# A change to a kernel

A Trainium2 kernel in raw Bass. Each change is traced through the code before it is run; then its result is given, and at the end why.

## The inputs

From the reference program:

~~~python
kernel_name = 'mk_vit_tower_d1_tok_img768_r4_37714f'
~~~

The reference program's inputs, by name, type and shape:

~~~text
x: float32 [64, 3, 112, 112]
L0_tok_ln1_g: float32 [3840]
L0_tok_ln1_b: float32 [3840]
L0_tok_w1: float32 [3840, 192]
L0_tok_b1: float32 [192]
L0_tok_ln2_g: float32 [960]
L0_tok_ln2_b: float32 [960]
L0_tok_w2: float32 [960, 192]
L0_tok_b2: float32 [192]
L0_attn_ln_g: float32 [192]
L0_attn_ln_b: float32 [192]
L0_attn_qw: float32 [192, 192]
L0_attn_qb: float32 [192]
L0_attn_kw: float32 [192, 192]
L0_attn_kb: float32 [192]
L0_attn_vw: float32 [192, 192]
L0_attn_vb: float32 [192]
L0_attn_inw: float32 [576, 192]
L0_attn_inb: float32 [576]
L0_attn_mow: float32 [192, 192]
L0_attn_mob: float32 [192]
L0_attn_ow: float32 [192, 192]
L0_attn_ob: float32 [192]
L0_ffn_norm1_w: float32 [192]
L0_ffn_norm1_b: float32 [192]
L0_ffn_qkv_w: float32 [576, 192]
L0_ffn_qkv_b: float32 [576]
L0_ffn_proj_w: float32 [192, 192]
L0_ffn_proj_b: float32 [192]
L0_ffn_norm2_w: float32 [192]
L0_ffn_norm2_b: float32 [192]
L0_ffn_w_gate: float32 [192, 8]
L0_ffn_W1: float32 [8, 192, 768]
L0_ffn_b1: float32 [8, 768]
L0_ffn_W2: float32 [8, 768, 192]
L0_ffn_b2: float32 [8, 192]
~~~

## The kernel

This version passes the check below. Parts that the changes do not touch are left out, as marked.

~~~python
from contextlib import ExitStack
import concourse.bass as bass
from concourse import mybir
F32 = mybir.dt.float32
BF16 = mybir.dt.bfloat16
I32 = mybir.dt.int32
U32 = mybir.dt.uint32
ALU = mybir.AluOpType
ACT = mybir.ActivationFunctionType
X = mybir.AxisListType.X
P = 128
B = 64
G = 7
T = G * G
D = 192
H2 = D // 2
EPS = 1e-5
CELL = 16
NC = 8
CH = 3
KC = CELL * CELL * CH // P
PATCH = 5 * CELL * CELL * CH
WAVE = PATCH // 4
NA = 7 * B
NB = 6 * B
WH = 6
WHD = D // WH
NWT = 11
POS = 66
FRONT = 0
STAT = 34
AH = 12
AHD = D // AH
NP = B // 2
E = 8
HID = 768
HC = HID // P
LOW = D - P
W1C = HID + HID // 2
ROWS = 128
NT = (2 * B * T + E * (ROWS - 1)) // ROWS
R = B * T + ROWS
DX = D + 1
NROW = E * R + ROWS
FAR = 1 << 20
TT = (T + 1) // 2
UNIT_AT = [(1, 2, 16), (2, 1, 16), (3, 0, 32)]
C_ID = 0
C_MK = C_ID + P
C_INV = C_MK + 10
C_SIX = C_INV + 4
C_KM = C_SIX + 2
C_NH = C_KM + 6
C_EPS = C_NH + 2
C_EI = C_EPS + 2
C_VAL = C_EI + E
C_ER = C_VAL + 2
C_J = C_ER + E
C_L8 = C_J + NT
C_TRI = C_L8 + E * E
C_ROW = C_TRI + P
C_SW = C_ROW + 2 * NP
C_SC = C_SW + 6 * STAT
NCONST = C_SC + 2
def run_slots(eng, n, depth, slot, unroll=2):
    def at(t, k, u, full):
        def item(lag):
            if not full and not 0 <= t - lag < n:
                return None
            return (t - lag, (u - lag) % unroll, k + (u - lag) // unroll)
        return item
    first = -(-(depth - 1) // unroll)
    last = n // unroll
# ... lines 74 to 80 left out
class Windows:
    def __init__(self, nc, ctx, sb, sem, A, const, ones, xnT, wqkv, colg, mowT, owT, hall, base_d, h2_d, pe1, pt1, pp, s):
        self.A = A
        self.nc, self.const, self.xnT, self.wqkv, self.colg, self.mowT, self.owT = nc, const, xnT, wqkv, colg, mowT, owT
        self.hall, self.base_d, self.h2_d, self.pe1, self.pt1, self.pp, self.s = hall, base_d, h2_d, pe1, pt1, pp, s
# ... lines 86 to 105 left out
    def gpsimd(self, pool):
        nc, xnT, stg = self.nc, self.xnT, self.stg
        pool.wait_ge(self.s["xh_out"], 24)
        def stage(i, u):
            if not (isinstance(i, int) and i < 2):
                pool.wait_ge(self.stg_used, i - 1)
            for h in range(2):
                src = xnT[:, h, bass.ds(FRONT + 6 * i, 6), :].rearrange("p (w s) b -> p s w b", s=3)
                last = nc.gpsimd.tensor_copy(stg[0:H2, u, h].rearrange("p s (w b) -> p s w b", w=2), src)
            last.then_inc(self.stg_set, 1)
        stage(1, 1)
        pool.wait_ge(self.pooled, 1)
        def add_up(i):
            pool.wait_ge(self.o_T, i)
            pool.wait_ge(self.w_pv, i + 1)
            nc.gpsimd.tensor_tensor(self.ob[:], self.pv[:, :, 0], self.pv[:, :, 1], ALU.add)
            pool.drain()
            nc.gpsimd.tensor_tensor(self.ob[:], self.ob[:], self.pv[:, :, 2], ALU.add).then_inc(self.w_o, 1)
# ... lines 124 to 131 left out
        def mix(item):
            i, u, _ = item(0)
            if u % 2 == 0:
                pool.wait_ge(self.mix_mm, i + 1)
                pool.wait_ge(self.acc_set, i + 1)
                nc.gpsimd.tensor_copy(self.st3[0:H2, u], self.accT[:, :, bass.ds(2 * i, 2), :].rearrange("p h t b -> p h (t b)")).then_inc(self.st3_set[0], 1)
        run_slots(pool, TT, 1, mix, 4)
    def tensor(self, pe):
        nc, mm = self.nc, self.nc.tensor.matmul
        pe1, pt1, pp, stg = self.pe1, self.pt1, self.pp, self.stg
        ident = self.const[:, C_ID:C_ID + P]
        pe.wait_ge(self.ones_row, 1)
        pe.wait_ge(self.stg0_set, 1)
        def qkv(i, u, s):
            if isinstance(i, int) and i == 0 and s < 2:
                pe.wait_ge(self.s["tok_free"], 26 + 2 * s)
            else:
                pe.wait_ge(self.qkv_out, 3 * i + s - 1)
            b = 2 * ((u + s) % 2)
            for n in range(2):
                mm(pe1[:, b + n, 0:288], stg[0:H2, u, 0, s], self.wqkv[0:H2, 0, n * 288:(n + 1) * 288], start=True, stop=False)
                last = mm(pe1[:, b + n, 0:288], stg[:, u, 1, s], self.wqkv[:, 1, n * 288:(n + 1) * 288], start=False, stop=True)
            last.then_inc(self.qkv_mm, 1)
            if s == 2:
                pe.drain().then_inc(self.stg_used, 1)
        def slot(item):
# ... lines 158 to 174 left out
            if c:
                i, u, _ = c
                pe.wait_ge(self.s["ow_ld"], 48)
                pe.wait_ge(self.o_out, i + 1)
                pe.wait_ge(self.so_out, i)
# ... lines 180 to 185 left out
        def mix(item):
            i, u, h = item(0)
            pe.wait_ge(self.st3_set[u % 2], 2 * h + u // 2 + 1)
            pe.wait_ge(self.h2_set, i + 1)
            mm(pe1[:, u, 0:D], self.st3[0:H2, u, 0], self.owT[0:H2, 0], start=True, stop=False)
            mm(pe1[:, u, 0:D], self.st3[:, u, 1], self.owT[:, 1], start=False, stop=True).then_inc(self.mix_mm, 1)
        run_slots(pe, TT, 1, mix, 4)
    def scalar(self, act):
        nc = self.nc
        pe1, pt1, pp, gall, colg = self.pe1, self.pt1, self.pp, self.gall, self.colg
        def gelus(parts):
            act.drain()
            for a, b in parts:
                part = gall[:, :, a:b].rearrange("p h t b -> p h (t b)")
                nc.scalar.activation(part, part, ACT.Gelu).then_inc(self.gelu_set, 1)
        act.wait_ge(self.s["tok_mm"], 25)
        for h in range(2):
            src = self.xnT[:, h, FRONT:FRONT + 6, :].rearrange("p (w s) b -> p s w b", s=3)
            last = nc.scalar.activation(self.stg[0:H2, 0, h].rearrange("p s (w b) -> p s w b", w=2), src, ACT.Copy)
        last.then_inc(self.stg0_set, 1)
        def qkv(i, u, s):
            if s == 0 and not (isinstance(i, int) and i < 2):
                act.wait_ge(self.qkv_free, i - 1)
            act.wait_ge(self.qkv_mm, 3 * i + s + 1)
            b = 2 * ((u + s) % 2)
            nc.scalar.activation(self.qkv[:, u, s].rearrange("p (n f) -> p n f", n=2), pe1[:, b:b + 2, 0:288], ACT.Copy).then_inc(self.qkv_out, 1)
        def slot(item):
            a, b, c = item(0), item(1), item(2)
            if a:
                qkv(*a[:2], 0)
            if a:
                qkv(*a[:2], 1)
            if b:
                i, u, _ = b
                act.wait_ge(self.w_sc, i + 1)
                nc.scalar.activation(self.ex[:], self.sc[:], ACT.Exp, scale=WHD ** -0.5).then_inc(self.w_ex, 1)
            if c:
                i, u, _ = c
                act.wait_ge(self.o_T, i + 1)
                nc.scalar.activation(self.oT[:], pt1[0:H2, :, 0:3 * P], ACT.Copy).then_inc(self.o_out, 1)
                if not a and not b:
                    gelus(((0, 16), (16, 32), (32, 48)))
            if a:
                qkv(*a[:2], 2)
            if c:
                i, u, _ = c
                act.wait_ge(self.so_mm, i + 1)
                for m in range(2):
                    dst = gall[:, m, bass.ds(6 * i, 6), :].rearrange("p (w s) b -> p s w b", s=3)
                    last = nc.scalar.activation(dst, pp[0:H2, m, 0:3 * P].rearrange("p (s w b) -> p s w b", s=3, w=2),
                                                ACT.Identity, bias=colg[:, m, 2:3])
                last.then_inc(self.so_out, 1)
        run_slots(act, NWT, 3, slot)
        gelus(((48, 66),))
        def mix(item):
            i, u, _ = item(0)
            if u % 2 == 1:
                act.wait_ge(self.mix_mm, i + 1)
                act.wait_ge(self.acc_set, i + 1)
                nc.scalar.activation(self.st3[0:H2, u], self.accT[:, :, bass.ds(2 * i, 2), :].rearrange("p h t b -> p h (t b)"), ACT.Copy).then_inc(self.st3_set[1], 1)
        run_slots(act, TT, 1, mix, 4)
    def set_ones_row(self, dve):
        self.nc.vector.memset(self.stg[H2:H2 + 1, :, 1].rearrange("p u s n -> p u (s n)"), 1.0).then_inc(self.ones_row, 1)
# ... lines 249 to 313 left out
        def mix(item):
            i, u, _ = item(0)
            dve.wait_ge(self.mix_mm, i + 5)
            row = self.hall[:, bass.ds(i, 1), :].rearrange("p o d -> p (o d)")
            v.tensor_tensor(row, row, self.pe1[:, u, 0:D], ALU.add).then_inc(self.h2_set, 1)
# ... lines 319 to 322 left out
        for dst, src in ((self.mowT[:], self.A["mowT"]), (self.owT[0:H2], self.A["owT"]), (self.owT[H2:H2 + 1, 1, :], self.A["ob"])):
# ... lines 324 to 335 left out
class Heads:
    def __init__(self, nc, ctx, sb, sem, A, const, ones, colg, x2, kbd, hall, h2_d, xs_d, yy_d, out, pe1, pt1, pp, s):
        self.nc, self.A, self.const, self.ones, self.colg, self.x2, self.kbd, self.hall = nc, A, const, ones, colg, x2, kbd, hall
        self.h2_d, self.xs_d, self.yy_d, self.out = h2_d, xs_d, yy_d, out
        self.pe1, self.pt1, self.pp, self.s = pe1, pt1, pp, s
# ... lines 341 to 369 left out
        self.idx = sb("idx", [P, 2], to=own)
# ... lines 371 to 375 left out
        self.dst = sb("dst", [P, 2, 2], I32, to=own)
# ... lines 377 to 406 left out
    def zero_tails(self, eng, experts):
        for e in experts:
            at = eng.value_load(self.meta[0:1, 2, e:e + 1], min_val=0, max_val=E * R - ROWS)
            eng.dma_start(self.xs_d[bass.ds(at, ROWS)], self.zero[:]).then_inc(self.zero_st, 16)
# ... lines 411 to 476 left out
        nc, v, st, const, hall, x2 = self.nc, self.nc.vector, self.st, self.const, self.hall, self.x2
        pe1, pp = self.pe1, self.pp
# ... lines 479 to 497 left out
        def row(t, i):
            return t[:, bass.ds(i, 1), :].rearrange("p o d -> p (o d)")
# ... lines 500 to 657 left out
        nc, f, pe1, pt1, pp, colg = self.nc, self.nc.scalar.activation, self.pe1, self.pt1, self.pp, self.colg
# ... lines 659 to 702 left out
        def expert(item):
            if not (b := item(1)):
                return
            i, u, h = b
            act.wait_ge(self.e_T, i + 3)
            f(self.xsT[:], pt1[:, u, 0:2 * ROWS].rearrange("p (h n) -> p h n", h=2), ACT.Copy).then_inc(self.e_xT, 1)
        def hidden(item):
            if not (b := item(2)):
                return
            i, u, h = b
            act.wait_ge(self.e_wc, i + 1)
            act.wait_ge(self.y_free, i + 1)
            act.wait_ge(self.e_h, i + 1)
            for c in range(HC):
                last = f(self.hT[:, u, c], pe1[:, 2 * u + c % 2, (c // 2) * ROWS:(c // 2 + 1) * ROWS], ACT.Gelu, bias=self.b1[:, u, c:c + 1])
                if c % 3 == 2:
                    last.then_inc(self.e_g, 1)
        def both(item):
            hidden(item)
            expert(item)
# ... lines 723 to 730 left out
        nc, mm, T_, pe1, pt1, pp = self.nc, self.nc.tensor.matmul, self.nc.tensor.transpose, self.pe1, self.pt1, self.pp
        ident, const = self.const[:, C_ID:C_ID + P], self.const
# ... lines 733 to 812 left out
                def chunk(n):
                    return pe1[:, 2 * u + n % 2, (n // 2) * ROWS:(n // 2 + 1) * ROWS]
# ... lines 815 to 835 left out
    def load_weights(self, sp):
        A = self.A
        for dst, src in ((self.wqk[0:H2], A["qkvT"]), (self.wqk[H2:H2 + 1, 1], A["qkvb"]), (self.wproj[0:H2], A["projT"]),
                         (self.wproj[H2:H2 + 1, 1], A["projb"]), (self.wgate[:], A["wgate"]), (self.n2[:, 0], A["n2"][0:1].to_broadcast([P, D])),
                         (self.n2[:, 1], A["n2"][1:2].to_broadcast([P, D]))):
            sp.dma_start(dst, src).then_inc(self.hw_ld, 16)
    def sync(self, sp):
        A, hall = self.A, self.hall
        sp.wait_ge(self.s["h2_st"], 160)
        starts = (0, NP // 16, NP // 4, NP // 2, NP)
        for g in range(4):
# ... lines 847 to 854 left out
        for dst, src in ((self.w1s[:], A["W1"].rearrange("e p f -> p e f")), (self.w2s[:], A["W2"].rearrange("e p c d -> p e (c d)")),
                         (self.b1s[:], A["b1"].rearrange("e p c -> p e c")),
                         (self.b2s[:].rearrange("p e d -> p (e d)"), A["b2"].rearrange("e d -> (e d)").unsqueeze(0).to_broadcast([P, E * D]))):
# ... lines 858 to 864 left out
        def slot(item):
            i, u, h = item(0)
            at = sp.value_load(self.meta[0:1, 1, bass.ds(i, 1)], min_val=0, max_val=E * R)
            sp.wait_ge(self.e_T, i + 1)
            sp.wait_ge(self.xs_used, i + 1)
            sp.dma_start(self.xs[:, u], self.xs_d[bass.ds(at, ROWS)]).then_inc(self.e_w[u], 16)
# ... lines 871 to 874 left out
        def load(n):
            for q in range(2):
                src = self.yy_d.rearrange("(i q t k) d -> q t i k d", q=2, t=B, k=2)[q, 0:T, 4 * n:4 * n + 4]
                sp.dma_start(self.yl[q * B:q * B + T, n % 4], src).then_inc(self.y_ld[n % 4], 16)
# ... lines 879 to 888 left out
def build(nc, A, out, stop=99):
    ctx = ExitStack()
    with ctx:
        def sem(name):
            return ctx.enter_context(nc.semaphore(name))
        def ps(name, shape):
            return ctx.enter_context(nc.psum_tensor(name, shape, F32))
        def sb(name, shape, dt=F32, to=None):
            return (to or ctx).enter_context(nc.sbuf_tensor(name, shape, dt))
        def dram(name, shape, dt=F32):
            return nc.dram_tensor(name, shape, dt, kind="Internal").ap()
# ... lines 900 to 903 left out
        const = sb("const", [P, NCONST])
        ones = sb("ones", [P, P])
        ident = const[:, C_ID:C_ID + P]
        wqkv = sb("wqkv", [H2 + 1, 2, 3 * D])
        colg = sb("colg", [H2, 2, 5])
# ... lines 909 to 914 left out
        wm = sb("wm", [P, 4, KC, D + 1], to=e1)
# ... lines 916 to 921 left out
        raw = sb("raw", [P, 8 * NA + 8 * NB], to=e1)
        sqs = sb("sqs", [P, 2, 2, NA], to=e1)
# ... lines 924 to 929 left out
        e0 = ExitStack()
        w1 = sb("w1", [P, 5, KC, D], to=e0)
        w2 = sb("w2", [P, 8, D], to=e0)
        gb = sb("gb", [P, 2, 38], to=e0)
        trow = sb("trow", [1, 2, D], to=e0)
        inw = sb("inw", [H2, 2, 3, D], to=e0)
        qkw = sb("qkw", [H2, 2, 3, D + 1], to=e0)
        inb = sb("inb", [H2 + 1, 3 * D], to=e0)
        cw1 = xm[:, 1, 0, :, 0:D]
        cw2 = xm[:, 1, 1, 0:2, 0:D]
        sums = xm[0:2, 1, 1, 2:4, 0:D]
        e0.close()
        wv = sb("wv", [P, 2, 2 * NA + 2 * NB], to=e1)
        wsq = sb("wsq", [P, 2, 2 * NA + 2 * NB], to=e1)
        wv6 = sb("wv6", [P, 6 * P], to=e1)
        wsq6 = sb("wsq6", [P, 6 * P], to=e1)
        sqt = sb("sqt", [P, KC * NA], to=e1)
        e1.close()
        pe1 = ps("pe1", [P, 4, 512])
        pt1 = ps("pt1", [P, 2, 512])
        pp = ps("pp", [P, 2, 512])
        c_ld, gb_ld, w_ld, w_ld2 = sem("c_ld"), sem("gb_ld"), sem("w_ld"), sem("w_ld2")
        w1_ld = [sem(f"w1_ld{n}") for n in range(5)]
        ones_set = sem("ones_set")
        wm_set, sum_mm, sums_set, bias_mm = sem("wm_set"), sem("sum_mm"), sem("sums_set"), sem("bias_mm")
        fold_mm, fold_out = sem("fold_mm"), sem("fold_out")
        x_ld = [sem("x_ld0"), sem("x_ld1"), sem("x_ld6")]
        raw_ld = sem("raw_ld")
        wave_set, wsq_set, sq_half, sq_free, sqs_set = sem("wave_set"), sem("wsq_set"), sem("sq_half"), sem("sq_free"), sem("sqs_set")
        tok_mm, tok_free = sem("tok_mm"), sem("tok_free")
        xh_set, xh_T, xh_out = sem("xh_set"), sem("xh_T"), sem("xh_out")
# ... lines 961 to 963 left out
        stat_mm, stat_out, rs_set = sem("stat_mm"), sem("stat_out"), sem("rs_set")
        bs_st = [sem(f"bs_st{n}") for n in range(4)]
        NTOK = 25
        s = {"xh_out": xh_out, "tok_mm": tok_mm, "tok_free": tok_free, "ow_ld": sem("ow_ld"), "base_ld": sem("base_ld"), "h2_st": sem("h2_st")}
        hall = sb("hall", [P, NP, D])
        mowT = sb("mowT", [H2, 2, D])
        owT = sb("owT", [H2 + 1, 2, D])
        wins = Windows(nc, ctx, sb, sem, A, const, ones, xnT, wqkv, colg, mowT, owT, hall, base_d, h2_d, pe1, pt1, pp, s) if stop >= 2 else None
        heads = Heads(nc, ctx, sb, sem, A, const, ones, colg, x2, kbd, hall, h2_d, xs_d, yy_d, out, pe1, pt1, pp, s) if stop >= 4 else None
        block = ctx.enter_context(nc.Block())
        def tile_of(r, pos):
            if pos == 3:
                return "last", 6, 14 * r + 6, 7
            i, j = (0, pos) if pos < 3 else (1, pos - 4)
            return i, 2 * j, 14 * r + 7 * i + 2 * j, 1
        eps_col = const[:, C_EPS:C_EPS + 1]
        def minus_half(n):
            return const[:, C_NH:C_NH + n]
        def back(r, pos, lag):
            if pos >= lag:
                return r, pos - lag
            return None if isinstance(r, int) and r == 0 else (r - 1, pos + 7 - lag)
        def number(tile):
            return 7 * tile[0] + tile[1]
        def is_last(tile):
            return isinstance(tile[0], int) and tile == (3, 3)
        def tiles(eng, slot, lags):
            for pos in range(7):
                slot(lambda lag, pos=pos: back(0, pos, lag))
            with eng.Fori(1, 3) as r:
                for pos in range(7):
                    slot(lambda lag, pos=pos, r=r: back(r, pos, lag))
            for pos in range(4 + lags):
                def at(lag, pos=pos):
                    tile = back(3, pos, lag)
                    return tile if tile[0] < 3 or tile[1] < 4 else None
                slot(at)
        @block.sync
        def _(sp):
            sp.dma_start(const[:], A["consts"]).then_inc(c_ld, 16)
            sp.dma_start(gb[:], A["gb"]).then_inc(gb_ld, 16)
            for s in (4, 0, 1, 2, 3):
                sp.dma_start(w1[:, s], A["w1"][:, s]).then_inc(w1_ld[s], 16)
            for dst, src in ((w2[:], A["w2"]), (trow[:], A["tok_b"])):
                sp.dma_start(dst, src).then_inc(w_ld, 16)
            for dst, src in ((inw[:], A["inw"]), (qkw[:], A["qkw"]), (inb[H2:H2 + 1, :], A["inb"]),
                             (colg[:], A["cols"])):
                sp.dma_start(dst, src).then_inc(w_ld2, 16)
            def load_x(i, b):
                if b < 2:
                    sp.dma_start(xm[:, b].rearrange("p a c n -> p a (c n)"), A["xm"][bass.ds(i, 2)].rearrange("a p f -> p a f")).then_inc(x_ld[b], 16)
                else:
                    sp.dma_start(x6[:].rearrange("p a c n -> p (a c n)"), A["x6"][bass.ds(i, 1)].rearrange("a p f -> p (a f)")).then_inc(x_ld[2], 16)
            def load_raw(i, b):
                if b < 2:
                    for src, f0, f1 in (("xwa", 0, 8 * NA), ("xwb", 8 * NA, 8 * NA + 8 * NB)):
                        sp.dma_start(raw[:, f0:f1].rearrange("p (a f) -> p a f", a=2), A[src][bass.ds(i, 2)].rearrange("a p f -> p a f")).then_inc(raw_ld, 16)
                else:
                    for f0, f1 in ((0, 2048), (2048, 3072)):
                        sp.dma_start(raw[:, f0:f1], A["xw6"][bass.ds(i, 1), :, f0:f1].rearrange("a p f -> p (a f)")).then_inc(raw_ld, 16)
            load_x(0, 0)
            load_raw(0, 0)
            sp.wait_ge(wave_set, 1)
            load_raw(0, 2)
            load_x(0, 2)
            def pair(r):
                sp.wait_ge(wave_set, 3 * r + 2)
                load_raw(2 * r + 1, 1)
                sp.wait_ge(tok_mm, 7 * r)
                load_x(2 * r + 1, 1)
                sp.wait_ge(wave_set, 3 * r + 3)
                load_raw(2 * r + 2, 0)
                sp.wait_ge(tok_mm, 7 * r + 3)
                load_x(2 * r + 2, 0)
                sp.wait_ge(tok_mm, 7 * r + 4)
                load_x(r + 1, 2)
                sp.wait_ge(wave_set, 3 * r + 4)
                load_raw(r + 1, 2)
            with sp.Fori(0, 3) as r:
                pair(r)
            sp.wait_ge(bs_set, 25)
            sp.dma_start(base_d[T - 1:T + 1].rearrange("t b d -> (t b) d"), bs[:, 3]).then_inc(bs_st[3], 16)
            if wins:
                wins.sync(sp, bs_st, heads)
# ... lines 1048 to 1053 left out
        def _(act):
            def squares(u, b, loads, a):
                act.wait_ge(x_ld[b], loads)
                act.wait_ge(sq_free, 2 * u + a + 1)
                src = xm[:, b, a].rearrange("p c n -> p (c n)") if b < 2 else x6[:, 2 * a:2 * a + 2].rearrange("p q c n -> p (q c n)")
                nc.scalar.activation(sqt[:, 0:src.shape[1]], src, ACT.Square).then_inc(sq_half, 1)
                if a == 1:
                    act.wait_ge(wave_set, u + 1)
                    nc.scalar.activation(wsq[:, b] if b < 2 else wsq6[:], wv[:, b] if b < 2 else wv6[:], ACT.Square).then_inc(wsq_set, 1)
            def store(tile):
                _, _, t0, dt = tile_of(*tile)
                k = tile[1] % 4
                if dt == 1:
                    act.dma_start(base_d[bass.ds(t0, 2)].rearrange("t b d -> (t b) d"), bs[:, k]).then_inc(bs_st[k], 16)
                else:
                    for q in range(2):
                        act.dma_start(base_d[bass.ds(t0 + q * dt, 1)].rearrange("t b d -> (t b) d"),
                                      bs[q * B:(q + 1) * B, k]).then_inc(bs_st[k], 16)
            def put_T(tile):
                n = number(tile)
                _, _, t0, dt = tile_of(*tile)
                act.wait_ge(xh_T, n + 1)
                for h in range(2):
                    src = pt1[0:H2, tile[1] % 2, h * P:(h + 1) * P].rearrange("p (t b) -> p t b", t=2)
                    for q in range(1 if dt == 1 else 2):
                        dst = xnT[:, h, bass.ds(FRONT + t0 + q * dt, 3 - dt if dt == 1 else 1), :]
                        last = nc.scalar.activation(dst, src if dt == 1 else src[:, q:q + 1, :], ACT.Identity,
                                                    bias=colg[:, h, 1:2], scale=colg[:, h, 0:1])
                last.then_inc(xh_out, 1)
            def stats(idx, b):
                act.wait_ge(stat_mm, idx + 1)
                nc.scalar.activation(rs[0:STAT, b], pp[0:STAT, 0, 0:NB], ACT.Copy)
                nc.scalar.activation(rs[B:B + STAT, b], pp[0:STAT, 0, B:NA], ACT.Copy).then_inc(stat_out, 1)
            act.wait_ge(wm_set, 1)
            act.wait_ge(fold_out, 1)
            act.wait_ge(rs_set, 1)
            squares(0, 0, 16, 0)
            squares(0, 0, 16, 1)
            squares(1, 2, 16, 0)
            def slot(at):
# ... lines 1094 to 1109 left out
                if (tile := at(2)):
                    n, k = number(tile), tile[1] % 4
                    act.wait_ge(bs_set, n + 1)
                    if not is_last(tile):
                        nc.scalar.activation(xh[:, k], xh[:, k], ACT.Copy, scale=st1[:, k, 11:12]).then_inc(xh_set, 1)
                        store(tile)
                if (tile := at(3)) and not is_last(tile):
                    put_T(tile)
            tiles(act, slot, 3)
            if wins:
                wins.scalar(act)
            if heads:
                heads.scalar(act)
        @block.gpsimd
        def _(pool):
            nc.gpsimd.memset(ones[:], 1.0).then_inc(ones_set, 1)
            nc.gpsimd.memset(rs[:], 0.0).then_inc(rs_set, 1)
            def add_squares(u, b, a):
# ... lines 1128 to 1140 left out
                if a == 1:
                    pool.drain().then_inc(sqs_set, 1)
            def root(n, k):
                pool.wait_ge(var_set, n + 1)
                nc.gpsimd.tensor_tensor(st1[:, k, 12:14], st1[:, k, 4:6], minus_half(2), ALU.pow).then_inc(var_r, 1)
# ... lines 1146 to 1163 left out
            def slot(at):
                if (tile := at(0)):
                    r, pos = tile
                    if isinstance(r, int) and r == 3:
                        if pos == 0:
                            pool.wait_ge(tok_mm, 18)
                            add_squares(10, 2, 0)
                            add_squares(10, 2, 1)
                    elif pos < 6:
                        u, b, _ = UNIT_AT[pos // 2]
                        pool.wait_ge(tok_mm, 7 * r + (0, 0, 3)[pos // 2])
                        add_squares(3 * r + u, b, pos % 2)
                    root(number(tile), pos % 4)
# ... lines 1177 to 1184 left out
        def _(dve):
            v = nc.vector
            v.memset(st1[0:1, 1, 14:15], 0.0).then_inc(tok_free, 3)
            dve.wait_ge(c_ld, 16)
            dve.wait_ge(gb_ld, 16)
# ... lines 1190 to 1195 left out
                dve.drain()
                v.scalar_tensor_tensor(wm[:, q, :, 0:D], cw1, const[:, C_MK + q:C_MK + q + 1], wm[:, q, :, 0:D], ALU.mult, ALU.add)
                v.tensor_scalar(wm[:, q, :, D:D + 1], const[:, C_MK + q:C_MK + q + 1].unsqueeze(1).to_broadcast([P, KC, 1]), 1.0, None, ALU.add)
            dve.wait_ge(w_ld, 16 * 2)
            v.tensor_tensor(cw2, w2[:, 6:8], gb[:, 0, 36:38].unsqueeze(2).to_broadcast([P, 2, D]), ALU.mult)
            v.tensor_tensor(ww[:, :, 0:D], w2[:, 0:6], gb[:, 0, 30:36].unsqueeze(2).to_broadcast([P, 6, D]), ALU.mult)
            dve.drain()
            for q in range(6):
                v.scalar_tensor_tensor(ww[:, q, 0:D], cw2[:, q // 4], const[:, C_MK + 4 + q:C_MK + 5 + q], ww[:, q, 0:D], ALU.mult, ALU.add)
            v.tensor_scalar(ww[:, :, D:D + 1], const[:, C_MK + 4:C_MK + 10].unsqueeze(2), 1.0, None, ALU.add)
            dve.drain().then_inc(wm_set, 1)
            dve.wait_ge(sum_mm, 1)
            v.tensor_copy(sums[:, 0], pp[0:2, 0, 0:D])
            v.tensor_copy(sums[:, 1], pp[0:2, 1, 0:D])
            dve.drain().then_inc(sums_set, 1)
            dve.wait_ge(fold_mm, 1)
            dve.wait_ge(w_ld2, 16 * 4)
            for h in range(2):
                v.tensor_copy(wqkv[0:H2, h, 0:2 * D], pe1[0:H2, 2 * h, 0:2 * D])
                v.tensor_copy(wqkv[0:H2, h, 2 * D:3 * D], pe1[0:H2, 2 * h + 1, 0:D])
            v.tensor_tensor(wqkv[H2:H2 + 1, 1, 0:2 * D], pt1[H2:H2 + 1, 0, 0:2 * D], inb[H2:H2 + 1, 0:2 * D], ALU.add)
            v.tensor_tensor(wqkv[H2:H2 + 1, 1, 2 * D:3 * D], pt1[H2:H2 + 1, 1, 0:D], inb[H2:H2 + 1, 2 * D:3 * D], ALU.add)
            dve.wait_ge(bias_mm, 1)
            v.tensor_copy(cb[:], pp[:, 0, 256:256 + D])
            v.tensor_copy(s1b[:], pp[:, 1, 0:D])
            v.tensor_copy(s2b[:], pp[:, 1, 256:256 + D])
            dve.drain().then_inc(fold_out, 1)
            def waves(u, b):
                dve.wait_ge(raw_ld, 32 * u + 32)
                parts = ((2, NA), (2, NB)) if b < 2 else ((4, P), (2, P))
                f0 = w0 = 0
                for rows, n in parts:
                    src = raw[:, f0:f0 + 4 * rows * n].rearrange("p (a k n) -> p a k n", a=rows, k=4)
                    w = (wv[:, b] if b < 2 else wv6[:])[:, w0:w0 + rows * n].rearrange("p (a n) -> p a n", a=rows)
                    v.tensor_tensor(w, src[:, :, 1], src[:, :, 2], ALU.add)
                    dve.drain()
                    v.tensor_tensor(w, w, src[:, :, 3], ALU.add)
                    dve.drain()
                    v.scalar_tensor_tensor(w, src[:, :, 0], 3.0, w, ALU.mult, ALU.subtract)
                    f0, w0 = f0 + 4 * rows * n, w0 + rows * n
                dve.drain().then_inc(wave_set, 1)
            def slot(at):
                t0, t1, t2 = at(0), at(1), at(2)
                if t0:
# ... lines 1240 to 1243 left out
                    elif pos in (0, 2, 4):
                        u, b, _ = UNIT_AT[pos // 2]
                        dve.wait_ge(tok_mm, 7 * r + (0, 0, 3)[pos // 2])
                        waves(3 * r + u, b)
                    st, y = st1[:, pos % 4], pe1[:, pos % 4]
# ... lines 1249 to 1258 left out
                if t2:
# ... lines 1260 to 1263 left out
                    if older:
                        dve.wait_ge(xh_T, number(older) + 1)
                    v.tensor_scalar(xh[:, k2], h2, s2[:, 8:9], s2[:, 10:11], ALU.subtract, ALU.mult)
                dve.drain()
# ... lines 1268 to 1277 left out
                if t0:
                    dve.wait_ge(tok_mm, number(t0) + 1)
                    v.tensor_tensor(m, stat, const[:, C_INV:C_INV + 4].rearrange("p (a c) -> p a c", a=2), ALU.mult)
                dve.drain()
# ... lines 1282 to 1286 left out
                if t1:
                    v.scalar_tensor_tensor(h1, y1[:, 256:256 + D], s1[:, 5:6], h1, ALU.mult, ALU.add).then_inc(tok_free, 1)
                if t0:
                    v.tensor_tensor(st[:, 4:6], e2, st[:, 4:6], ALU.subtract)
# ... lines 1291 to 1307 left out
        def _(pe):
# ... lines 1309 to 1312 left out
                pe.wait_ge(w1_ld[s], 16)
                for c in range(KC):
                    mm(pp[0:2, 0, 0:D], gb[:, :, s * KC + c], w1[:, s, c], start=(s == 4 and c == 0), stop=(s == 3 and c == KC - 1))
            pe.wait_ge(w_ld, 16 * 2)
            for n in range(8):
                k = 64 if n == 7 else P
                last = mm(pp[0:2, 1, 0:D], gb[0:k, :, 30 + n], w2[0:k, n], start=(n == 0), stop=(n == 7))
            last.then_inc(sum_mm, 1)
            pe.wait_ge(w_ld2, 16 * 4)
            for h in range(2):
                for g in range(3):
                    dst = pe1[0:H2, 2 * h + g // 2, (g % 2) * D:(g % 2) * D + D]
                    for m in range(2):
                        mm(dst, qkw[:, m, g, h * H2:(h + 1) * H2], inw[:, m, g], start=(m == 0), stop=(m == 1))
            for g in range(3):
                for m in range(2):
                    dst = pt1[H2:H2 + 1, g // 2, (g % 2) * D:(g % 2) * D + D]
                    last = mm(dst, qkw[:, m, g, D:D + 1], inw[:, m, g], start=(m == 0), stop=(m == 1))
            last.then_inc(fold_mm, 1)
            pe.wait_ge(sums_set, 1)
            row = [ident[0:2, n:n + 1].to_broadcast([2, P]) for n in range(2)]
            mm(pp[:, 0, 256:256 + D], row[1], sums[:, 0], start=True, stop=False)
            mm(pp[:, 0, 256:256 + D], row[1], sums[:, 1], start=False, stop=False)
            for n in range(2):
                mm(pp[:, 0, 256:256 + D], ones[0:1, :], trow[0:1, n], start=False, stop=(n == 1))
            mm(pp[:, 1, 0:D], row[0], sums[:, 0], start=True, stop=True)
            mm(pp[:, 1, 256:256 + D], row[0], sums[:, 1], start=True, stop=True).then_inc(bias_mm, 1)
            pe.wait_ge(fold_out, 1)
            def tokens(n, b, j0, k, unit):
                pe.wait_ge(tok_free, n + 1)
                y = pe1[:, k]
                def cell(q, c):
                    if b == 2:
                        return x6[:, q, c]
                    n0 = (j0 + q % 2) * B
                    return xm[:, b, q // 2, c, n0:n0 + P]
                def cell_squares(q):
                    if b == 2:
                        return sq6[:, q]
                    n0 = (j0 + q % 2) * B
                    return sqs[:, b, q // 2, n0:n0 + P]
                def wave(rows, col, q):
                    if b == 2:
                        return col[:, q * P:(q + 1) * P]
                    n0 = (q // 2) * NA + (j0 + q % 2) * B if q < 4 else 2 * NA + (q - 4) * NB + j0 * B
                    return rows[:, b, n0:n0 + P]
                if unit:
                    pe.wait_ge(x_ld[b], unit[1])
                for q in range(4):
                    if q == 2 and b < 2 and unit:
                        u, idx = unit[0], unit[2]
                        pe.wait_ge(sqs_set, u + 1)
                        pe.wait_ge(wsq_set, u + 1)
                        out, w = pp[0:STAT, 0], const[:, C_SW:C_SC].rearrange("p (a m) -> p a m", m=STAT)
                        for a in range(2):
                            mm(out[:, 0:NA], w[:, a], sqs[:, b, a], start=(a == 0), stop=False, skip_group_check=True)
                        for a in range(2):
                            mm(out[:, 0:NA], w[:, 2 + a], wsq[:, b, a * NA:(a + 1) * NA], start=False, stop=False, skip_group_check=True)
                        for a in range(2):
                            last = mm(out[:, 0:NB], w[:, 4 + a], wsq[:, b, 2 * NA + a * NB:2 * NA + (a + 1) * NB], start=False, stop=(a == 1), skip_group_check=True)
                        last.then_inc(stat_mm, 1)
                    for c in range(KC):
                        mm(y[:, 0:D + 1], cell(q, c), wm[:, q, c], start=(q + c == 0), stop=(q == 3 and c == KC - 1))
                if unit:
                    pe.wait_ge(wave_set, unit[0] + 1)
                for q in range(6):
                    mm(y[:, 256:256 + D + 1], wave(wv, wv6, q), ww[:, q], start=(q == 0), stop=(q == 5))
                if b < 2:
                    if unit:
                        pe.wait_ge(stat_out, unit[2] + 1)
                    stat = y.rearrange("p (a c) -> p a c", a=2)[:, :, D + 1]
                    mm(stat, rs[0:B + STAT, b, j0 * B:j0 * B + P], const[0:B + STAT, C_SC:C_SC + 2], start=True, stop=True).then_inc(tok_mm, 1)
                    return
                pe.wait_ge(wsq_set, unit[0] + 1)
                for q in range(6):
                    mm(y[:, 256 + D + 1:256 + D + 2], wave(wsq, wsq6, q), ww[:, q, D:D + 1], start=(q == 0), stop=(q == 5))
                pe.wait_ge(sqs_set, unit[0] + 1)
                for q in range(4):
                    last = mm(y[:, D + 1:D + 2], cell_squares(q), wm[:, q, 0, D:D + 1], start=(q == 0), stop=(q == 3))
                last.then_inc(tok_mm, 1)
            def transpose(tile):
                n = number(tile)
                pe.wait_ge(xh_set, n + 1)
                older = back(tile[0], tile[1], (1, 3, 2, 2, 2, 2, 2)[tile[1]])
                if older:
                    pe.wait_ge(xh_out, number(older) + 1)
                for h in range(2):
                    last = nc.tensor.transpose(pt1[0:H2, tile[1] % 2, h * P:(h + 1) * P],
                                               xh[:, tile[1] % 4, h * H2:(h + 1) * H2], ident)
                last.then_inc(xh_T, 1)
            def slot(at):
                if (tile := at(0)):
                    r, pos = tile
                    tail = isinstance(r, int) and r == 3
                    unit = {0: (3 * r, 16 * r + 16, 2 * r), 3: (3 * r + 1, 16 * r + 16, None), 4: (3 * r + 2, 16 * r + 16, 2 * r + 1)}.get(pos)
                    tokens(number(tile), 0 if pos < 3 else 2 if pos == 3 else 1, tile_of(r, pos)[1], pos % 4, unit)
                if (tile := at(3)) and not is_last(tile):
                    transpose(tile)
            tiles(pe, slot, 3)
# ... lines 1412 to 1424 left out
    rows = np.ascontiguousarray(m.transpose(0, 2, 3, 1, 4))
# ... lines 1426 to 1430 left out
    both = np.concatenate([low[:, :, :, 0:NC - 1], low[:, :, :, 1:NC]], 1)
# ... lines 1432 to 1441 left out
    def main_rows(a):
        n = a.shape[1]
        a = a.reshape(16, 16, 5, CH, n)
        out = []
        for s in (1, 2, 3, 4, 0):
            t = a[:, :, s]
            if s == 0:
                t = np.roll(t, (8, 8), (0, 1))
            t = t.reshape(2, 8, 2, 4, 2, CH, n).transpose(0, 2, 1, 3, 4, 5, 6)
            out.append(t.reshape(P, KC, n))
        return np.ascontiguousarray(np.stack(out, 1))
# ... lines 1453 to 1473 left out
    def halves(a):
        return np.ascontiguousarray(a.reshape(2, H2, -1).transpose(1, 0, 2))
# ... lines 1476 to 1479 left out
    cols = [f[n][:, None] for n in ("L0_attn_ln_g", "L0_attn_ln_b", "L0_attn_mob", "L0_ffn_norm1_w", "L0_ffn_norm1_b")]
# ... lines 1481 to 1531 left out
def kernel(**inputs):
    import numpy as np
    import concourse.bacc as bacc
    from concourse.bass_utils import run_bass_kernel_spmd
    nc = bacc.Bacc("TRN2", target_bir_lowering=False, num_devices=1)
    arrays = lay_out(inputs)
    aps = {n: nc.dram_tensor(f"in_{n}", a.shape, mybir.dt.from_np(a.dtype), kind="ExternalInput").ap() for n, a in arrays.items()}
    out = nc.dram_tensor("out", (B, T, D), F32, kind="ExternalOutput").ap()
    build(nc, aps, out)
    r = run_bass_kernel_spmd(nc, [{f"in_{n}": a for n, a in arrays.items()}], core_ids=[0])
    return r.results[0]["out"]
~~~

## The check

Each version is built for the chip and then run in the instruction-level simulator with its race detector on. The run must end, and the outputs must be finite and agree with the reference within bounds. A version can fail by a data race, a semaphore race, a deadlock, NaN or inf, wrong values, a read of memory that it has not written, or a refusal by the build. The simulator fills memory that was never written with NaN and refuses most reads of bytes that still belong to an earlier tile. The race detector takes semaphore waits and drains, with what follows from them, as order. Queue order serves between TensorE's matmuls and transposes, except in the row-tile case below; on another engine it does not order a compute instruction's write after an earlier compute instruction's read, whatever the distance. It also counts as data races, when nothing orders them, two engines on one PSUM bank and 32-partition quadrant, reads included; two matmuls from different row tiles of one tiling mode into one bank and quadrant; and two Pool instructions in which different Q7 cores both read or both write the same 16 partitions, the cores being counted from each operand's start partition. A wait on an engine's compute instruction covers its earlier compute instructions. Most reads of SBUF or PSUM bytes last written under another tensor's name are refused, padding included.

## Change 1, to the kernel above

~~~diff
--- before.py
+++ after.py
@@ -932,13 +932,13 @@
         w2 = sb("w2", [P, 8, D], to=e0)
         gb = sb("gb", [P, 2, 38], to=e0)
         trow = sb("trow", [1, 2, D], to=e0)
-        inw = sb("inw", [H2, 2, 3, D], to=e0)
-        qkw = sb("qkw", [H2, 2, 3, D + 1], to=e0)
-        inb = sb("inb", [H2 + 1, 3 * D], to=e0)
         cw1 = xm[:, 1, 0, :, 0:D]
         cw2 = xm[:, 1, 1, 0:2, 0:D]
         sums = xm[0:2, 1, 1, 2:4, 0:D]
         e0.close()
+        inw = raw[0:H2, 0:6 * D].rearrange("p (m g d) -> p m g d", m=2, g=3)
+        qkw = raw[0:H2, 6 * D:12 * D + 6].rearrange("p (m g d) -> p m g d", m=2, g=3)
+        inb = raw[0:1, 13 * D:16 * D]
         wv = sb("wv", [P, 2, 2 * NA + 2 * NB], to=e1)
         wsq = sb("wsq", [P, 2, 2 * NA + 2 * NB], to=e1)
         wv6 = sb("wv6", [P, 6 * P], to=e1)
@@ -952,7 +952,7 @@
         w1_ld = [sem(f"w1_ld{n}") for n in range(5)]
         ones_set = sem("ones_set")
         wm_set, sum_mm, sums_set, bias_mm = sem("wm_set"), sem("sum_mm"), sem("sums_set"), sem("bias_mm")
-        fold_mm, fold_out = sem("fold_mm"), sem("fold_out")
+        fold_mm, fold_out, bias_out = sem("fold_mm"), sem("fold_out"), sem("bias_out")
         x_ld = [sem("x_ld0"), sem("x_ld1"), sem("x_ld6")]
         raw_ld = sem("raw_ld")
         wave_set, wsq_set, sq_half, sq_free, sqs_set = sem("wave_set"), sem("wsq_set"), sem("sq_half"), sem("sq_free"), sem("sqs_set")
@@ -1004,11 +1004,8 @@
             sp.dma_start(gb[:], A["gb"]).then_inc(gb_ld, 16)
             for s in (4, 0, 1, 2, 3):
                 sp.dma_start(w1[:, s], A["w1"][:, s]).then_inc(w1_ld[s], 16)
-            for dst, src in ((w2[:], A["w2"]), (trow[:], A["tok_b"])):
+            for dst, src in ((w2[:], A["w2"]), (trow[:], A["tok_b"]), (colg[:], A["cols"])):
                 sp.dma_start(dst, src).then_inc(w_ld, 16)
-            for dst, src in ((inw[:], A["inw"]), (qkw[:], A["qkw"]), (inb[H2:H2 + 1, :], A["inb"]),
-                             (colg[:], A["cols"])):
-                sp.dma_start(dst, src).then_inc(w_ld2, 16)
             def load_x(i, b):
                 if b < 2:
                     sp.dma_start(xm[:, b].rearrange("p a c n -> p a (c n)"), A["xm"][bass.ds(i, 2)].rearrange("a p f -> p a f")).then_inc(x_ld[b], 16)
@@ -1027,10 +1024,10 @@
             load_raw(0, 2)
             load_x(0, 2)
             def pair(r):
+                sp.wait_ge(tok_mm, 7 * r)
+                load_x(2 * r + 1, 1)
                 sp.wait_ge(wave_set, 3 * r + 2)
                 load_raw(2 * r + 1, 1)
-                sp.wait_ge(tok_mm, 7 * r)
-                load_x(2 * r + 1, 1)
                 sp.wait_ge(wave_set, 3 * r + 3)
                 load_raw(2 * r + 2, 0)
                 sp.wait_ge(tok_mm, 7 * r + 3)
@@ -1039,8 +1036,12 @@
                 load_x(r + 1, 2)
                 sp.wait_ge(wave_set, 3 * r + 4)
                 load_raw(r + 1, 2)
+            sp.wait_ge(bias_mm, 1)
             with sp.Fori(0, 3) as r:
                 pair(r)
+            sp.wait_ge(wave_set, 11)
+            for dst, src in ((inw, A["inw"]), (qkw, A["qkw"]), (inb, A["inb"])):
+                sp.dma_start(dst, src).then_inc(w_ld2, 16)
             sp.wait_ge(bs_set, 25)
             sp.dma_start(base_d[T - 1:T + 1].rearrange("t b d -> (t b) d"), bs[:, 3]).then_inc(bs_st[3], 16)
             if wins:
@@ -1084,8 +1085,13 @@
                 act.wait_ge(stat_mm, idx + 1)
                 nc.scalar.activation(rs[0:STAT, b], pp[0:STAT, 0, 0:NB], ACT.Copy)
                 nc.scalar.activation(rs[B:B + STAT, b], pp[0:STAT, 0, B:NA], ACT.Copy).then_inc(stat_out, 1)
-            act.wait_ge(wm_set, 1)
-            act.wait_ge(fold_out, 1)
+            def fold():
+                act.wait_ge(fold_mm, 1)
+                for h in range(2):
+                    rows = slice(0, H2 + h)
+                    nc.scalar.activation(wqkv[rows, h, 0:2 * D], pp[rows, h, 0:2 * D], ACT.Copy)
+                    nc.scalar.activation(wqkv[rows, h, 2 * D:3 * D], pt1[rows, h, 256:256 + D], ACT.Copy).then_inc(fold_out, 1)
+            act.wait_ge(w_ld, 16 * 3)
             act.wait_ge(rs_set, 1)
             squares(0, 0, 16, 0)
             squares(0, 0, 16, 1)
@@ -1115,6 +1121,8 @@
                         store(tile)
                 if (tile := at(3)) and not is_last(tile):
                     put_T(tile)
+                    if isinstance(tile[0], int) and tile == (3, 2):
+                        fold()
             tiles(act, slot, 3)
             if wins:
                 wins.scalar(act)
@@ -1196,7 +1204,7 @@
                 dve.drain()
                 v.scalar_tensor_tensor(wm[:, q, :, 0:D], cw1, const[:, C_MK + q:C_MK + q + 1], wm[:, q, :, 0:D], ALU.mult, ALU.add)
                 v.tensor_scalar(wm[:, q, :, D:D + 1], const[:, C_MK + q:C_MK + q + 1].unsqueeze(1).to_broadcast([P, KC, 1]), 1.0, None, ALU.add)
-            dve.wait_ge(w_ld, 16 * 2)
+            dve.wait_ge(w_ld, 16 * 3)
             v.tensor_tensor(cw2, w2[:, 6:8], gb[:, 0, 36:38].unsqueeze(2).to_broadcast([P, 2, D]), ALU.mult)
             v.tensor_tensor(ww[:, :, 0:D], w2[:, 0:6], gb[:, 0, 30:36].unsqueeze(2).to_broadcast([P, 6, D]), ALU.mult)
             dve.drain()
@@ -1208,18 +1216,11 @@
             v.tensor_copy(sums[:, 0], pp[0:2, 0, 0:D])
             v.tensor_copy(sums[:, 1], pp[0:2, 1, 0:D])
             dve.drain().then_inc(sums_set, 1)
-            dve.wait_ge(fold_mm, 1)
-            dve.wait_ge(w_ld2, 16 * 4)
-            for h in range(2):
-                v.tensor_copy(wqkv[0:H2, h, 0:2 * D], pe1[0:H2, 2 * h, 0:2 * D])
-                v.tensor_copy(wqkv[0:H2, h, 2 * D:3 * D], pe1[0:H2, 2 * h + 1, 0:D])
-            v.tensor_tensor(wqkv[H2:H2 + 1, 1, 0:2 * D], pt1[H2:H2 + 1, 0, 0:2 * D], inb[H2:H2 + 1, 0:2 * D], ALU.add)
-            v.tensor_tensor(wqkv[H2:H2 + 1, 1, 2 * D:3 * D], pt1[H2:H2 + 1, 1, 0:D], inb[H2:H2 + 1, 2 * D:3 * D], ALU.add)
             dve.wait_ge(bias_mm, 1)
             v.tensor_copy(cb[:], pp[:, 0, 256:256 + D])
             v.tensor_copy(s1b[:], pp[:, 1, 0:D])
             v.tensor_copy(s2b[:], pp[:, 1, 256:256 + D])
-            dve.drain().then_inc(fold_out, 1)
+            dve.drain().then_inc(bias_out, 1)
             def waves(u, b):
                 dve.wait_ge(raw_ld, 32 * u + 32)
                 parts = ((2, NA), (2, NB)) if b < 2 else ((4, P), (2, P))
@@ -1313,33 +1314,35 @@
                 pe.wait_ge(w1_ld[s], 16)
                 for c in range(KC):
                     mm(pp[0:2, 0, 0:D], gb[:, :, s * KC + c], w1[:, s, c], start=(s == 4 and c == 0), stop=(s == 3 and c == KC - 1))
-            pe.wait_ge(w_ld, 16 * 2)
+            pe.wait_ge(w_ld, 16 * 3)
             for n in range(8):
                 k = 64 if n == 7 else P
                 last = mm(pp[0:2, 1, 0:D], gb[0:k, :, 30 + n], w2[0:k, n], start=(n == 0), stop=(n == 7))
             last.then_inc(sum_mm, 1)
-            pe.wait_ge(w_ld2, 16 * 4)
-            for h in range(2):
+            def biases():
+                pe.wait_ge(sums_set, 1)
+                row = [ident[0:2, n:n + 1].to_broadcast([2, P]) for n in range(2)]
+                mm(pp[:, 0, 256:256 + D], row[1], sums[:, 0], start=True, stop=False)
+                mm(pp[:, 0, 256:256 + D], row[1], sums[:, 1], start=False, stop=False)
+                for n in range(2):
+                    mm(pp[:, 0, 256:256 + D], ones[0:1, :], trow[0:1, n], start=False, stop=(n == 1))
+                mm(pp[:, 1, 0:D], row[0], sums[:, 0], start=True, stop=True)
+                mm(pp[:, 1, 256:256 + D], row[0], sums[:, 1], start=True, stop=True).then_inc(bias_mm, 1)
+            def fold():
+                pe.wait_ge(w_ld2, 16 * 3)
+                pe.wait_ge(stat_out, 7)
+                for h in range(2):
+                    for g in range(3):
+                        dst = pp[0:H2, h, g * D:(g + 1) * D] if g < 2 else pt1[0:H2, h, 256:256 + D]
+                        for m in range(2):
+                            mm(dst, qkw[:, m, g, h * H2:(h + 1) * H2], inw[:, m, g], start=(m == 0), stop=(m == 1), skip_group_check=True)
                 for g in range(3):
-                    dst = pe1[0:H2, 2 * h + g // 2, (g % 2) * D:(g % 2) * D + D]
+                    dst = pp[H2:H2 + 1, 1, g * D:(g + 1) * D] if g < 2 else pt1[H2:H2 + 1, 1, 256:256 + D]
                     for m in range(2):
-                        mm(dst, qkw[:, m, g, h * H2:(h + 1) * H2], inw[:, m, g], start=(m == 0), stop=(m == 1))
-            for g in range(3):
-                for m in range(2):
-                    dst = pt1[H2:H2 + 1, g // 2, (g % 2) * D:(g % 2) * D + D]
-                    last = mm(dst, qkw[:, m, g, D:D + 1], inw[:, m, g], start=(m == 0), stop=(m == 1))
-            last.then_inc(fold_mm, 1)
-            pe.wait_ge(sums_set, 1)
-            row = [ident[0:2, n:n + 1].to_broadcast([2, P]) for n in range(2)]
-            mm(pp[:, 0, 256:256 + D], row[1], sums[:, 0], start=True, stop=False)
-            mm(pp[:, 0, 256:256 + D], row[1], sums[:, 1], start=False, stop=False)
-            for n in range(2):
-                mm(pp[:, 0, 256:256 + D], ones[0:1, :], trow[0:1, n], start=False, stop=(n == 1))
-            mm(pp[:, 1, 0:D], row[0], sums[:, 0], start=True, stop=True)
-            mm(pp[:, 1, 256:256 + D], row[0], sums[:, 1], start=True, stop=True).then_inc(bias_mm, 1)
-            pe.wait_ge(fold_out, 1)
-            def tokens(n, b, j0, k, unit):
-                pe.wait_ge(tok_free, n + 1)
+                        mm(dst, qkw[:, m, g, D:D + 1], inw[:, m, g], start=(m == 0), stop=False, skip_group_check=True)
+                    last = mm(dst, ones[0:1, 0:1], inb[:, g * D:(g + 1) * D], start=False, stop=True, skip_group_check=True)
+                last.then_inc(fold_mm, 1)
+            def tokens(n, b, j0, k, unit, parts="mw"):
                 y = pe1[:, k]
                 def cell(q, c):
                     if b == 2:
@@ -1356,23 +1359,33 @@
                         return col[:, q * P:(q + 1) * P]
                     n0 = (q // 2) * NA + (j0 + q % 2) * B if q < 4 else 2 * NA + (q - 4) * NB + j0 * B
                     return rows[:, b, n0:n0 + P]
-                if unit:
-                    pe.wait_ge(x_ld[b], unit[1])
-                for q in range(4):
-                    if q == 2 and b < 2 and unit:
-                        u, idx = unit[0], unit[2]
-                        pe.wait_ge(sqs_set, u + 1)
-                        pe.wait_ge(wsq_set, u + 1)
-                        out, w = pp[0:STAT, 0], const[:, C_SW:C_SC].rearrange("p (a m) -> p a m", m=STAT)
-                        for a in range(2):
-                            mm(out[:, 0:NA], w[:, a], sqs[:, b, a], start=(a == 0), stop=False, skip_group_check=True)
-                        for a in range(2):
-                            mm(out[:, 0:NA], w[:, 2 + a], wsq[:, b, a * NA:(a + 1) * NA], start=False, stop=False, skip_group_check=True)
-                        for a in range(2):
-                            last = mm(out[:, 0:NB], w[:, 4 + a], wsq[:, b, 2 * NA + a * NB:2 * NA + (a + 1) * NB], start=False, stop=(a == 1), skip_group_check=True)
-                        last.then_inc(stat_mm, 1)
-                    for c in range(KC):
-                        mm(y[:, 0:D + 1], cell(q, c), wm[:, q, c], start=(q + c == 0), stop=(q == 3 and c == KC - 1))
+                def unit_stats():
+                    u, idx = unit[0], unit[2]
+                    pe.wait_ge(sqs_set, u + 1)
+                    pe.wait_ge(wsq_set, u + 1)
+                    out, w = pp[0:STAT, 0], const[:, C_SW:C_SC].rearrange("p (a m) -> p a m", m=STAT)
+                    for a in range(2):
+                        mm(out[:, 0:NA], w[:, a], sqs[:, b, a], start=(a == 0), stop=False, skip_group_check=True)
+                    for a in range(2):
+                        mm(out[:, 0:NA], w[:, 2 + a], wsq[:, b, a * NA:(a + 1) * NA], start=False, stop=False, skip_group_check=True)
+                    for a in range(2):
+                        last = mm(out[:, 0:NB], w[:, 4 + a], wsq[:, b, 2 * NA + a * NB:2 * NA + (a + 1) * NB], start=False, stop=(a == 1), skip_group_check=True)
+                    last.then_inc(stat_mm, 1)
+                first = unit and unit[2] is not None and isinstance(n, int) and n == 0
+                if "m" in parts:
+                    pe.wait_ge(tok_free, n + 1)
+                    if unit:
+                        pe.wait_ge(x_ld[b], unit[1])
+                    for q in range(4):
+                        if q == 2 and b < 2 and unit and not first:
+                            unit_stats()
+                        for c in range(KC):
+                            mm(y[:, 0:D + 1], cell(q, c), wm[:, q, c], start=(q + c == 0), stop=(q == 3 and c == KC - 1))
+                if "w" not in parts:
+                    return
+                if first:
+                    pe.wait_ge(bias_out, 1)
+                    unit_stats()
                 if unit:
                     pe.wait_ge(wave_set, unit[0] + 1)
                 for q in range(6):
@@ -1405,7 +1418,18 @@
                     r, pos = tile
                     tail = isinstance(r, int) and r == 3
                     unit = {0: (3 * r, 16 * r + 16, 2 * r), 3: (3 * r + 1, 16 * r + 16, None), 4: (3 * r + 2, 16 * r + 16, 2 * r + 1)}.get(pos)
-                    tokens(number(tile), 0 if pos < 3 else 2 if pos == 3 else 1, tile_of(r, pos)[1], pos % 4, unit)
+                    if isinstance(r, int) and r == 0 and pos < 3:
+                        if pos == 0:
+                            pe.wait_ge(wm_set, 1)
+                            tokens(0, 0, 0, 0, unit, "m")
+                            biases()
+                            for part in "mw":
+                                for n in range(part == "m", 3):
+                                    tokens(n, 0, 2 * n, n, unit if n == 0 else None, part)
+                    else:
+                        tokens(number(tile), 0 if pos < 3 else 2 if pos == 3 else 1, tile_of(r, pos)[1], pos % 4, unit)
+                    if tail and pos == 3:
+                        fold()
                 if (tile := at(3)) and not is_last(tile):
                     transpose(tile)
             tiles(pe, slot, 3)
~~~

### Trace

1. The hunks, in order.
 - `inw`, `qkw`, `inb` stop being tensors in `e0` and become views of `raw`: columns 0:1152, 1152:2310 and 2496:3072, with `inb` on partition 0.
 - Semaphore `bias_out` is added.
 - `colg` moves to `w_ld` (now 48), and `w_ld2` now reaches 48.
 - SP: `pair` issues `load_x(2r+1, 1)` first, waits for `bias_mm` before the loop, and loads the three weights after `wave_set` 11.
 - ACT: a `fold()` copies `pp` and `pt1` into `wqkv` after `put_T((3, 2))`. The start waits become `w_ld` 48 and `rs_set`.
 - DVE: the fold copies go, and the last drain increments `bias_out`.
 - PE: `biases()` and `fold()` become functions, `tokens` is split into parts "m" and "w", and `fold()` runs at tail position 3.

2. Views of `raw`. `raw` has 8*448 + 8*384 = 6656 columns, so 3072 fits. 1152 = 2*3*192 and 1158 = 2*3*193, so both rearranges are exact. The writer is SP after `sp.wait_ge(wave_set, 11)`. The last unit is 10, so its wave completion makes 11, and all DVE reads of `raw` are over. The last `load_raw` had landed before that, since `waves` waits on `raw_ld`. The loads are clean.

3. ACT now starts before `wm_set`. Does `sqt` lie on weights still being read? Bytes from the start of `e0`: `w1` 23040, `w2` 6144, `gb` 304, `trow` 1536, 31024 in all. In the reused area: `wv` 13312, `wsq` 13312, `wv6` 3072, `wsq6` 3072, so `sqt` starts at 32768. No overlap is left. The `wsq` write waits for `wave_set` 1, which DVE issues after its wait on `bias_mm`, after PE has read `w1`, `gb` and `trow`. This closes.

4. Start-up order, checked for deadlock. PE waits for `wm_set`, then `tok_free` 1 (3 given by the memset) and `x_ld[0]`, and runs "m" of tile 0. `biases()` needs `sums_set`, which DVE gives after `sum_mm`. DVE then needs `bias_mm`, gives `bias_out`, and runs unit 0's waves. PE runs "m" for n = 1, 2 (`tok_free` 2 and 3), then "w" for 0, 1, 2. The first "w" waits for `bias_out`, `sqs_set` 1 and `wsq_set` 1, none of which needs a later PE instruction. `unit` is None for n = 1, 2, and `first` is then None. No cycle shows.

5. Does the split break accumulation? "m" closes its group in columns 0:193 of bank k before "w" starts at column 256. The second `start=True` clears only bits, and group one is never added to again. `unit_stats` writes `pp` bank 0 after `bias_out`, so after DVE's reads. Clean.

6. `xm[:, 1]` holds `cw1`, `cw2` and `sums`. SP's `load_x(1, 1)` now comes after `bias_mm`, which follows `sums_set` and the PE reads of `sums`. Closed.

7. PE `fold()` on `pp`. Bank h receives columns 0:384; each group is complete before the next start. Row 96 is quadrant 3, a separate zero region. The last user of `pp` bank 0 is ACT's `stats` for idx 6, the seventh, and `pe.wait_ge(stat_out, 7)` covers it. Bank 1 was last read by DVE before `bias_out`. `pp` is clean. The K = 1 matmul reads `ones[0:1, 0:1]` and `inb` on partition 0, both starting at partition 0.

8. PE `fold()` on `pt1`. It writes `pt1[0:H2, h, 256:256 + D]` in both banks. The bytes are disjoint from the transposes' columns 0:256, but the bank and quadrants are the same. The Trainium skill (PSUM) says two engines on one bank and 32-partition quadrant collide whatever the columns. So which ACT reads of `pt1` may still be open?

9. The tail by hand. PE slot 1 transposes (2, 5), number 19, into bank 1; slot 2 transposes (2, 6), number 20, into bank 0. Slot 3 runs `tokens(24)`, then `fold()`, and only then `transpose((3, 0))`. ACT reads them in `put_T`: number 19 at the end of ACT slot 1, number 20 at the end of ACT slot 2.

10. What has PE waited for by then? `transpose` of number 20 waits `xh_set` 21, and `older` = back(2, 6, 2) = (2, 4), so `xh_out` 19. That covers `put_T` only through number 18. `xh_set` 21 is issued in ACT slot 1 before `put_T` of number 19. The wait that would cover number 20, `xh_out` 21 with lag 1, belongs to `transpose((3, 0))`, which stands after `fold()`.

11. Could another wait in PE slot 3 carry the order? `tok_free` 25 is 3 plus 22, hence tile 21, given in DVE slot 1. It would have to depend on ACT's slot 3 to cover `put_T` of number 20; DVE's printed waits there are on `xh_T` and `tok_mm`. `stat_out` 7 was already needed by tile 21's tokens in PE slot 0, before `transpose` of number 20 exists. `x_ld[2]` 64 comes from a load issued after `tok_mm` 18. `wave_set` 11, `sqs_set` 11 and `wsq_set` 11 belong to unit 10. `w_ld2` follows only `wave_set` 11 on SP. Some ACT, DVE and Pool slot lines are left out, but a covering event would have to come after ACT's wait for `xh_T` 21, which PE gives only in slot 2. Nothing printed does this.

12. So PE's g = 2 matmuls into `pt1` bank 0, quadrants 0 to 2, are unordered against ACT's reads for tile 20, and those into bank 1 against tile 19. The DMA latency may separate them in time, but it is not a wait.

13. Remaining places. ACT's `fold()` waits for `fold_mm`, and it precedes `stg0_set`, which the window matmuls wait for, so `wqkv` is complete. Later transposes write columns 0:256 and leave the fold's data. The 97-row copy reads row 96 of `pp` and `pt1` bank 1, written by the g loops. Nobody waits on `fold_out`, which is harmless.

14. Weighing: start-up, the `raw` views and `pp` close on printed waits. One fault stands: `fold()` enters both `pt1` banks with only `xh_out` 19 behind it, while ACT still owes reads for tiles 19 and 20. The forecast is a PSUM bank race between TensorE and ScalarE; the residual doubt is an unseen wait.

Verdict before the run: it fails with a data race (chance of passing: 13 in 100).

### Result

The version failed with a data race.

~~~text
PsumBankConflict: PSUM bank conflict (core 0): PE WRITE(pt1) and the earlier Activation READ(pt1) both use PSUM bank 4, partitions 0-31, and nothing orders them: the earlier instruction is Activation instruction #142 and engine PE is only synchronized with Activation instructions through #135.
Prior Instruction I-762 : ACT Activation out=[dt.float32@xnT_set+6720:[[8448, 96], [1, 128]]] in=[dt.float32@pt1_set+128:[[1024, 96], [1, 128]], dt.float32@colg_set+6:[[10, 96], [1, 1]], dt.float32@colg_set+5:[[10, 96], [1, 1]], 0] func=ActivationFunctionType.Identity  update:S[xh_out]++1
Current Instruction I-5379 :  PE Matmult out=[dt.float32@pt1_set+256:[[1024, 96], [1, 192]]] in=[dt.float32@raw_set+384:[[6656, 96], [1, 192]], dt.float32@raw_set+1538:[[6656, 96], [1, 96]]] start_tensor_calc=True stop_tensor_calc=False tile_size=(128, 128) tile_position=(0, 0) 
~~~

## Trying a fix

Steps 8 to 12 found it. Activation instruction #142 (I-762) is a `put_T` read of `pt1` columns 128:256 in bank 4; PE's I-5379 is the g = 2 matmul of `fold()`, synchronized only through #135. A wait for `xh_out` 21 covers both banks. `fold()`'s `raw` reads also trail `tok_mm` 25.

~~~diff
--- before.py
+++ after.py
@@ -1332,4 +1332,5 @@
                 pe.wait_ge(w_ld2, 16 * 3)
                 pe.wait_ge(stat_out, 7)
+                pe.wait_ge(xh_out, 21)
                 for h in range(2):
                     for g in range(3):
@@ -1419,4 +1420,6 @@
                     tail = isinstance(r, int) and r == 3
                     unit = {0: (3 * r, 16 * r + 16, 2 * r), 3: (3 * r + 1, 16 * r + 16, None), 4: (3 * r + 2, 16 * r + 16, 2 * r + 1)}.get(pos)
+                    if tail and pos == 3:
+                        fold()
                     if isinstance(r, int) and r == 0 and pos < 3:
                         if pos == 0:
@@ -1429,6 +1432,4 @@
                     else:
                         tokens(number(tile), 0 if pos < 3 else 2 if pos == 3 else 1, tile_of(r, pos)[1], pos % 4, unit)
-                    if tail and pos == 3:
-                        fold()
                 if (tile := at(3)) and not is_last(tile):
                     transpose(tile)
~~~

`xh_out` 21 means tile 20's `put_T` is done, so neither `pt1` bank has an open reader, and later transposes are not yet issued. ACT gives it in tail slot 2, without tile 24. With `fold()` before `tokens(24)`, `tok_mm` 25 and `bs_set` 25 also cover its reads of `raw`, whose bytes later tensors may reuse after `e1.close()`. The doubt is a left-out writer that waits for less, or a left-out cycle. Chance of passing: 77 in 100.

The patched version passed the check.

The run confirms that with both edits no race is left in the check; the patched version was not run on a chip. The wait for `xh_out` 21 cures the fault and gives up the overlap of `fold()` with the `put_T` reads of tiles 19 and 20. The move before `tokens(24)` adds more order than this pair needs: that tile's matmuls now also stand behind `w_ld2` 48 and the fold. It rested on a guess at left-out writers, and no run tested it alone.

## Why change 1 failed

Two engines that use one PSUM bank and 32-partition quadrant must be ordered, whatever the columns; the Trainium skill's PSUM page and the check both state this. On a chip an overlap raises `PSUM_COLLISION` and can corrupt data; whether the weight loads' delay would hide it is not run. Before the change the fold ran at start-up, before any transpose, so `put_T` had read nothing yet.

The trace in hindsight. The forecast was right, by the real cause. Step 10 decided it, with steps 8 and 9. One detail of step 11 is too strict: an event that follows `xh_out` 21, given at the end of ACT slot 2, would already cover number 20, so a dependence on ACT's slot 3 was not needed. The step's conclusion stands. The second claim of step 12, bank 1 against tile 19, is not shown by the failing run, since the checker stopped at the first pair. In the patched version the wait for `xh_out` 21 covers both pairs. Step 11 rested partly on left-out ACT, DVE and Pool slot lines; the failing run settles that doubt for tile 20.

To carry over. When a block of matmuls borrows free columns of a PSUM bank in use, check that every access by another engine to that bank in the same quadrants, read or write, is ordered before or after those matmuls. A wait that stands only in a later transpose does not order an earlier access before them.
